# A change to a kernel

A Trainium2 kernel in Tile for eight cores. Each change is traced through the code before it is run; then its result is given, and at the end why.

## The inputs

From the reference program:

~~~python
kernel_name = 'mk_xattn_ffn_d1_seqx_r8_7ddd89'
~~~

The reference program's inputs, by name, type and shape, before any split over the cores:

~~~text
x: bfloat16 [64, 64, 256]
ctx_1024: bfloat16 [64, 64, 128]
L0_xattn_Wq: bfloat16 [256, 256]
L0_xattn_bq: bfloat16 [256]
L0_xattn_Wk: bfloat16 [128, 256]
L0_xattn_bk: bfloat16 [256]
L0_xattn_Wv: bfloat16 [128, 256]
L0_xattn_bv: bfloat16 [256]
L0_xattn_Wkv_dca: bfloat16 [128, 512]
L0_xattn_bkv_dca: bfloat16 [512]
L0_xattn_qn_w: bfloat16 [16]
L0_xattn_qn_b: bfloat16 [16]
L0_xattn_kn_w: bfloat16 [16]
L0_xattn_kn_b: bfloat16 [16]
L0_xattn_kn_dca_w: bfloat16 [16]
L0_xattn_kn_dca_b: bfloat16 [16]
L0_xattn_Wo: bfloat16 [256, 256]
L0_xattn_bo: bfloat16 [256]
L0_ffn_router_weight: bfloat16 [16, 256]
L0_ffn_e_bias: bfloat16 [16]
L0_ffn_w_up: bfloat16 [16, 256, 128]
L0_ffn_w_down: bfloat16 [16, 128, 256]
L0_ffn_shared_up: bfloat16 [256, 512]
L0_ffn_shared_down: bfloat16 [512, 256]
~~~

## The kernel

This version passes the check below.

~~~python
import numpy as np
import ml_dtypes
from concourse import bass, mybir
from concourse.libnrt import (
    PhysicalAddress,
    get_dma_mask_from_physical,
    logical_to_physical_core_id,
)
BF = mybir.dt.bfloat16
F32 = mybir.dt.float32
U32 = mybir.dt.uint32
ALU = mybir.AluOpType
ACT = mybir.ActivationFunctionType
AX = mybir.AxisListType.X
def input_shard_spec():
    ax = ("core_a", "core_b", "hbm")
    return {"x": (ax, None, None), "ctx_1024": (ax, None, None)}
def _consts():
    p = np.arange(128)
    ident = np.eye(128, dtype=np.float32)
    gblk = np.kron(np.eye(8), np.ones((16, 16))).astype(np.float32) / 16
    dsel = np.zeros((128, 2, 32), np.float32)
    rsel = np.zeros((128, 2, 128), np.float32)
    for j in range(32):
        g, cc, eo = (j >> 2) & 1, (j >> 1) & 1, j & 1
        for key in range(64):
            if (key >= 48) == bool(g):
                dsel[64 * eo + key, cc, j] = 1
                if j < 8:
                    rsel[j::32, cc, 64 * eo + key] = 1
    msk = np.zeros((128, 2, 256), np.float32)
    n = np.arange(256) % 64
    msk[0, 1] = n < 48
    msk[1, 1] = n >= 48
    msk[2, 0] = 1
    ca = np.concatenate([a.reshape(128, -1) for a in (ident, gblk, dsel, rsel, msk)], 1)
    cb = np.zeros((128, 6, 128), np.float32)
    for k in range(6):
        cb[k, k] = 1
    cb = cb.reshape(128, -1)
    iota = np.broadcast_to(np.arange(16, dtype=np.float32), (128, 16))
    lt = np.zeros((4, 4), np.float32)
    for g in range(4):
        for j in range(g):
            lt[g, j] = 1
    em = np.stack([(p % 32 < 16), (p % 32 >= 16)], 1).astype(np.float32)
    cf = np.concatenate([iota, np.broadcast_to(lt.reshape(1, 16), (128, 16)), em], 1)
    bf = ml_dtypes.bfloat16
    return ca.astype(bf), cb.astype(bf), np.ascontiguousarray(cf, np.float32)
BIAS = ((0, 0), (0, 0))
class _Plan:
    LAT = 190
    SAME = {"DVE": 130, "ACT": 60, "POOL": 100, "PE": 0, "SP": 0}
    def __init__(self, nbanks):
        self.ops, self.lw, self.rd, self.t0 = [], {}, {}, {}
        self.nbanks = nbanks
        self.bias = 0
    def given(self, key, t):
        self.t0[key] = t
    def op(self, engs, fn, r=(), w=(), mode=None, bonus=0, extra=0):
        i = len(self.ops)
        deps, ready = set(), 0
        for k in r:
            if k in self.lw:
                deps.add(self.lw[k])
            ready = max(ready, self.t0.get(k, 0))
            self.rd.setdefault(k, []).append(i)
        for k in w:
            if k in self.lw:
                deps.add(self.lw[k])
            ready = max(ready, self.t0.get(k, 0))
            deps.update(j for j in self.rd.get(k, []) if j != i)
            self.lw[k] = i
            self.rd[k] = []
        pts = [k for k in (*r, *w) if isinstance(k, _PT)]
        for p in pts:
            p.users.append(i)
        self.ops.append(dict(engs=engs, fn=fn, deps=deps, ready=ready, pts=set(pts), mode=mode, bonus=bonus + self.bias,
                             extra=extra))
        return i
    def schedule(self):
        n = len(self.ops)
        succ = [[] for _ in range(n)]
        for i, o in enumerate(self.ops):
            for d in o["deps"]:
                succ[d].append(i)
        pri = [0.0] * n
        for i in range(n - 1, -1, -1):
            o = self.ops[i]
            c = min(c for _, c in o["engs"]) + o["extra"]
            pri[i] = c + max([pri[j] + self.LAT for j in succ[i]], default=0)
        pri = [p + o["bonus"] for p, o in zip(pri, self.ops)]
        left = [len(o["deps"]) for o in self.ops]
        ready = {i for i in range(n) if left[i] == 0}
        free, mode = {}, None
        bank = [0.0] * self.nbanks
        held = {}
        fin, eng_of, order = [0.0] * n, [None] * n, []
        pleft = {}
        for i, o in enumerate(self.ops):
            for p in o["pts"]:
                pleft[p] = pleft.get(p, 0) + 1
        while ready:
            cand = []
            for i in ready:
                o = self.ops[i]
                best = None
                for e, c in o["engs"]:
                    st = max(free.get(e, 0), o["ready"])
                    for d in o["deps"]:
                        st = max(st, fin[d] + (self.SAME[e] if eng_of[d] == e else self.LAT))
                    if e == "PE" and o["mode"] != mode:
                        c = c + 105
                    new = [p for p in o["pts"] if p not in held]
                    if new:
                        fb = sorted(b for b in bank if b is not None)
                        if len(fb) < len(new):
                            st = None
                        else:
                            st = max(st, fb[len(new) - 1] + self.LAT)
                    if st is not None and (best is None or st + c < best[1]):
                        best = (st, st + c, e)
                if best:
                    cand.append((best, i))
            assert cand, "no bank free"
            t = min(c[0][0] for c in cand)
            (st, end, e), i = max((c for c in cand if c[0][0] <= t + 40), key=lambda c: pri[c[1]])
            o = self.ops[i]
            ready.discard(i)
            for p in sorted(o["pts"], key=id):
                if p not in held:
                    k = min((k for k in range(self.nbanks) if bank[k] is not None), key=lambda k: bank[k])
                    held[p] = k
                    p.bank = k
                    bank[k] = None
            if e == "PE":
                mode = o["mode"]
            free[e] = end
            fin[i] = end + o["extra"]
            eng_of[i] = e
            for p in o["pts"]:
                pleft[p] -= 1
                if pleft[p] == 0:
                    bank[held[p]] = end
            order.append((st, i, e, end))
            for j in succ[i]:
                left[j] -= 1
                if left[j] == 0:
                    ready.add(j)
        order.sort(key=lambda x: x[0])
        return order
class _ST:
    def __init__(self, make):
        self.make, self.t = make, None
    def __getitem__(self, k):
        if self.t is None:
            self.t = self.make()
        return self.t[k]
class _PT:
    def __init__(self, shape, dtype, name):
        self.shape, self.dtype, self.name = shape, dtype, name
        self.users, self.bank, self.t = [], None, None
    def __getitem__(self, k):
        return self.t[k]
def kernel(tc, ins, outs):
    from contextlib import ExitStack
    with ExitStack() as es:
        _body(tc, ins, outs, es)
def _body(tc, ins, outs, es):
    nc = tc.nc
    V, S, G, T, D = nc.vector, nc.scalar, nc.gpsimd, nc.tensor, nc.sync
    HANDLE = {"DVE": V, "ACT": S, "POOL": G, "PE": T, "SP": D}
    ap = lambda t: t[tuple(slice(None) for _ in t.shape)]
    A = lambda n: ap(ins["L0_xattn_" + n])
    Fw = lambda n: ap(ins["L0_ffn_" + n])
    ca_np, cb_np, cf_np = _consts()
    ca_d = nc.inline_tensor(ca_np, name="ca_c")
    cb_d = nc.inline_tensor(cb_np, name="cb_c")
    cf_d = nc.inline_tensor(cf_np, name="cf_c")
    cp = es.enter_context(tc.sbuf_pool(name="const", bufs=1))
    ps = es.enter_context(tc.psum_pool(name="ps", bufs=1))
    dp_ = es.enter_context(tc.tile_pool(name="dram", bufs=1, space=bass.MemoryType.DRAM))
    es.enter_context(tc.manual_schedule())
    def mm(out, lhsT, rhs, start=True, stop=True):
        T.matmul(out, lhsT, rhs, start=start, stop=stop, skip_group_check=True)
    def sb(shape, dt, name):
        return cp.tile(shape, dt, name=name)
    def cpy(e, out, in_):
        (e.copy if e is S else e.tensor_copy)(out=out, in_=in_)
    def rot(name, bufs=6):
        return _ST(lambda: cp.tile([128, 2, 256], BF, name=name, tag=name, bufs=bufs))
    NB = 8
    P = _Plan(NB)
    xt = sb([128, 4, 256], BF, "xt")
    ct = sb([128, 4, 128], BF, "ct")
    ca = sb([128, ca_np.shape[1]], BF, "ca")
    cb = sb([128, cb_np.shape[1]], BF, "cb")
    cf = sb([128, cf_np.shape[1]], F32, "cf")
    wq = sb([128, 2, 256], BF, "wq")
    wk = sb([128, 2, 256], BF, "wk")
    wd = sb([128, 512], BF, "wd")
    wo = sb([128, 2, 258], BF, "wo")
    R = sb([3, 2, 256], BF, "R")
    rr = sb([1, 512], BF, "rr")
    prm = sb([128, 4], BF, "prm")
    eb = sb([128, 16], BF, "eb")
    bo = sb([128, 256], BF, "bo")
    rw = sb([16, 256], BF, "rw")
    wup = sb([128, 16, 2, 128], BF, "wup")
    wdn = sb([128, 16, 256], BF, "wdn")
    shu = sb([128, 2, 512], BF, "shu")
    shd = sb([128, 4, 256], BF, "shd")
    junk = sb([128, 512], BF, "junk")
    ones = sb([128, 1], BF, "ones")
    eps5 = sb([128, 1], F32, "eps5")
    eps6 = sb([128, 1], F32, "eps6")
    ctm = sb([128, 8, 2, 64], BF, "ctm")
    ctd = sb([128, 8, 2, 64], BF, "ctd")
    bc = sb([128, 256], BF, "bc")
    recv = sb([128, 2, 8, 512], BF, "recv")
    vbd = [sb([128, 4, 8, 2, 16], BF, f"vbd{h}") for h in range(2)]
    mx = [sb([128, 2, 4, 32], BF, f"mx{h}") for h in range(2)]
    cwz = [sb([128, 256], BF, f"cwz{h}") for h in range(2)]
    cbb = [sb([128, 16, 256], BF, f"cbb{h}") for h in range(2)]
    osb = [sb([128, 512], BF, f"osb{h}") for h in range(2)]
    cwd = [dp_.tile([16, 256], BF, name=f"cwd{h}") for h in range(2)]
    row = lambda a: a.rearrange("(o n) -> o n", o=1)
    xf = ap(ins["x"]).rearrange("b t d -> (b t) d").rearrange("(t p) d -> p t d", p=128)
    cxf = ap(ins["ctx_1024"]).rearrange("b t d -> (b t) d").rearrange("(t p) d -> p t d", p=128)
    G.memset(R[:], 0.0)
    S.dma_start(out=ct[:], in_=cxf)
    D.dma_start(out=xt[:, 0:2], in_=xf[:, 0:2])
    S.dma_start(out=wk[:, 0], in_=A("Wk"))
    D.dma_start(out=ca[:], in_=ca_d[:, :])
    S.dma_start(out=wk[:, 1], in_=A("Wv"))
    D.dma_start(out=wq[:], in_=A("Wq").rearrange("(c p) n -> p c n", p=128))
    S.dma_start(out=wd[:], in_=A("Wkv_dca"))
    S.preload_act_table_set("natural_log_exp_and_others")
    D.dma_start(out=xt[:, 2:4], in_=xf[:, 2:4])
    G.dma_start(out=R[2:3, 0], in_=row(A("bq")))
    for i, nm in enumerate(("bk", "bv")):
        G.dma_start(out=rr[:, 256 * i:256 * i + 256], in_=row(A(nm)))
    G.dma_start(out=R[1:2], in_=A("bkv_dca").rearrange("(o t n) -> o t n", o=1, t=2))
    D.dma_start(out=cf[:], in_=cf_d[:, :])
    for i, nm in enumerate(("qn_w", "qn_b", "kn_w", "kn_dca_w")):
        D.dma_start(out=prm[:, i:i + 1],
                    in_=row(A(nm)).rearrange("o (n i) -> o n i", i=1).broadcast_to([8, 16, 1]))
    D.dma_start(out=bo[:], in_=A("bo").partition_broadcast(128))
    D.dma_start(out=wo[:, :, 0:256], in_=A("Wo").rearrange("(c p) n -> p c n", p=128))
    D.dma_start(out=rw[:], in_=Fw("router_weight"))
    D.dma_start(out=shu[:], in_=Fw("shared_up").rearrange("(p c) n -> p c n", c=2))
    D.dma_start(out=shd[:], in_=Fw("shared_down").rearrange("(k p) n -> p k n", p=128))
    D.dma_start(out=eb[:], in_=Fw("e_bias").partition_broadcast(128))
    D.dma_start(out=cb[:], in_=cb_d[:, :])
    for i in range(2):
        s8 = slice(8 * i, 8 * i + 8)
        D.dma_start(out=wup[:, s8], in_=Fw("w_up")[s8].rearrange("e (p c) n -> p e c n", c=2))
        D.dma_start(out=wdn[:, s8], in_=Fw("w_down")[s8].rearrange("e p n -> p e n"))
    for k, t in dict(xt0=2900, ct=3500, ca=4300, wk=5200, wq=5200, xt1=5500, wd=5800, R=4600, cf=6500, prm=8800,
                     bo=9400, wo=10200, rw=10800, shu=11800, shd=12600, eb=12000, cb=13500, wupA=15000, wdnA=16600,
                     wupB=18200, wdnB=19800).items():
        P.given(k, t)
    V.memset(ctm[:], 0.0)
    V.memset(ctd[:], 0.0)
    V.memset(bc[:], 0.0)
    V.memset(eps5[:], 1e-5)
    V.memset(eps6[:], 1e-6)
    V.memset(ones[:], 1.0)
    V.memset(junk[:], 0.0)
    for t in vbd + mx + cwz + [recv]:
        G.memset(t[:], 0.0)
    P.given("vbd0", 5000), P.given("vbd1", 6000), P.given("0:mx0", 6500), P.given("cwz0", 7000)
    ident = ca[:, 0:128]
    gblk = ca[:, 128:256]
    dsel = ca[:, 256:320].rearrange("p (k n) -> p k n", n=32)
    rsel = ca[:, 320:576].rearrange("p (k n) -> p k n", n=128)
    sel = cb[:].rearrange("p (e n) -> p e n", n=128)
    msk = ca[:, 576:1088].rearrange("p (q n) -> p q n", q=2)
    iota = cf[:, 0:16]
    ltm = cf[:, 16:32].rearrange("p (a b) -> p a b", a=4)
    em = cf[:, 32:34]
    CL = 0.56
    dv = lambda n, x=1, p=0: [("DVE", 68 + 1.042 * n / x + 58 * p)]
    ac = lambda n, sbuf=0, p=0: [("ACT", (n + (112 if sbuf else 61)) / 1.2 + 93 * p)]
    po = lambda n: [("POOL", 184 + 1.8 * n)]
    pe = lambda cols: [("PE", cols * CL)]
    op = P.op
    wqc = sb([128, 2, 256], BF, "wqc")
    wkc = sb([128, 256], BF, "wkc")
    wdc = sb([128, 256], BF, "wdc")
    wkv = wk[:].rearrange("p a (h t d) -> p (a h) t d", t=2, d=16)
    g16 = lambda a: a.rearrange("p (h d) -> p h d", d=16)
    def centre(dst, src, parts, n, nm, r, w):
        sm = sb([parts, n], F32, "sm" + nm)
        op(dv(256), lambda e: e.tensor_reduce(out=sm[:], in_=src, axis=AX, op=ALU.add), r=[r], w=["sm" + nm])
        op(dv(256), lambda e: e.scalar_tensor_tensor(
            out=dst, in0=sm[:].unsqueeze(2).broadcast_to([parts, n, 16]), scalar=-1.0 / 16, in1=src,
            op0=ALU.mult, op1=ALU.add), r=[r, "sm" + nm], w=[w])
    def ln1(h):
        x2 = xt[:, 2 * h:2 * h + 2]
        k = f"{h}:"
        st = sb([128, 2, 6], F32, f"st{h}")
        mv = sb([128, 2, 2], F32, f"mv{h}")
        rs = sb([128, 2], F32, f"rs{h}")
        xh = sb([128, 2, 256], BF, f"xh{h}")
        for t in range(2):
            op(dv(256), lambda e, t=t: e.bn_stats(out=st[:, t], in_=x2[:, t]), r=[f"xt{h}"], w=[k + f"st{t}"])
            op(dv(6), lambda e, t=t: e.bn_aggr(out=mv[:, t], in_=st[:, t]), r=[k + f"st{t}"], w=[k + "mv"])
        op(ac(2, 1, 1), lambda e: e.activation(rs[:], mv[:, :, 1], ACT.Ln, bias=eps5[:]), r=[k + "mv"], w=[k + "rs"])
        op(ac(2, 1), lambda e: e.activation(rs[:], rs[:], ACT.Exp, scale=-0.5), r=[k + "rs"], w=[k + "rs"])
        for t in range(2):
            op(dv(256, 4, 2), lambda e, t=t: e.tensor_scalar(xh[:, t], x2[:, t], mv[:, t, 0:1], rs[:, t:t + 1],
                                                             ALU.subtract, ALU.mult),
               r=[k + "mv", k + "rs", f"xt{h}"], w=[k + f"xh{t}"])
        return mv, xh
    lns = [ln1(0)]
    for c in range(2):
        centre(g16(wqc[:, c]), g16(wq[:, c]), 128, 16, f"q{c}", "wq", "wqc")
    centre(g16(wkc[:]), wkv[:, :, 0], 128, 16, "k", "wk", "wkc")
    centre(g16(wdc[:]), g16(wd[:, 0:256]), 128, 16, "d", "wd", "wdc")
    op(dv(512, 2), lambda e: e.tensor_copy(out=R[0:1].rearrange("o t (h d) -> o t h d", d=16),
                                           in_=rr[:].rearrange("o (h t d) -> o t h d", t=2, d=16)), r=["R"], w=["R0"])
    centre(g16(bc[0:3]), g16(R[:, 0]), 3, 16, "b", "R0", "bc")
    lns.append(ln1(1))
    for i in range(2):
        cps = _PT([128, 4, 64], BF, "cps")
        def tr(e, i=i, cps=cps):
            for t in range(2):
                T.transpose(cps[:, 2 * t:2 * t + 2].rearrange("p b k -> p (b k)"), ct[:, 2 * i + t], ident)
        op(pe(256), tr, r=["ct", "ca"], w=[cps])
        b4 = slice(4 * i, 4 * i + 4)
        for nm, dst, ks in (("m", ctm, slice(0, 48)), ("d", ctd, slice(48, 64))):
            for dup in range(2):
                op(dv(192, 2) + ac(192), lambda e, dst=dst, ks=ks, dup=dup, b4=b4, cps=cps: cpy(
                    e, dst[:, b4, dup, ks], cps[:, :, ks]), r=[cps], w=[f"ct{nm}{i}{dup}"])
    prf = sb([128, 4], F32, "prf")
    kw = sb([128, 2, 2], F32, "kw")
    op(dv(4), lambda e: e.tensor_copy(out=prf[:], in_=prm[:]), r=["prm"], w=["prf"])
    for i in range(2):
        op(dv(2), lambda e, i=i: e.tensor_scalar(kw[:, i], em, prf[:, 2 + i:3 + i], 0.25, ALU.mult, ALU.mult),
           r=["prf", "cf"], w=["kw"])
    identf = sb([128, 128], F32, "identf")
    op(dv(128, 2), lambda e: e.tensor_copy(out=identf[:], in_=ident), r=["ca"], w=["identf"])
    vcol = sb([128, 2], F32, "vcol")
    vc_ps = _PT([128, 2], F32, "vc_ps")
    def vcm(e):
        for c in range(2):
            mm(vc_ps[:, c:c + 1], R[0:2, 1, 128 * c:128 * c + 128], ones[0:2, 0:1])
    op(pe(100), vcm, r=["R0"], w=[vc_ps], mode="r")
    op(dv(2), lambda e: e.tensor_copy(out=vcol[:], in_=vc_ps[:]), r=[vc_ps], w=["vcol"])
    rwt = sb([128, 2, 16], BF, "rwt")
    rw_ps = _PT([128, 2, 16], BF, "rw_ps")
    def rwm(e):
        for c in range(2):
            T.transpose(rw_ps[:, c], rw[:, c::2], ident[0:16, 0:16])
    op(pe(100), rwm, r=["rw", "ca"], w=[rw_ps], mode="r")
    op(dv(32), lambda e: e.tensor_copy(out=rwt[:], in_=rw_ps[:]), r=[rw_ps], w=["rwt"])
    mbo = sb([128, 1], F32, "mbo")
    mcw = sb([128, 2], F32, "mcw")
    op(dv(256), lambda e: e.tensor_reduce(out=mbo[:], in_=bo[:], axis=AX, op=ALU.add), r=["bo"], w=["mbo"])
    op(po(1), lambda e: e.tensor_scalar(mbo[:], mbo[:], 1.0 / 256, None, ALU.mult), r=["mbo"], w=["mbo"])
    op(dv(512), lambda e: e.tensor_reduce(out=mcw[:], in_=wo[:, :, 0:256], axis=AX, op=ALU.add), r=["wo"], w=["mcw"])
    op(dv(2), lambda e: e.tensor_scalar(wo[:, :, 256], mcw[:], 1.0 / 256, None, ALU.mult), r=["mcw"], w=["wom"])
    op(dv(2), lambda e: e.scalar_tensor_tensor(out=wo[:, :, 257], in0=mcw[:], scalar=1.0 / 256, in1=wo[:, :, 256],
                                               op0=ALU.mult, op1=ALU.subtract), r=["mcw", "wom"], w=["wom"])
    RS = [slice(32 * r, 32 * r + 32) for r in range(4)]
    def attention(h):
        b0 = 4 * h
        K = lambda n: f"{h}:{n}"
        t_ = lambda shape, dt, n: sb([128] + shape, dt, f"{n}_{h}")
        x2 = xt[:, 2 * h:2 * h + 2]
        mv, xh = lns[h]
        xc = t_([2, 256], F32, "xc")
        mxb = t_([2], F32, "mxb")
        op(po(512), lambda e: e.tensor_tensor(out=xc[:], in0=x2, in1=bo[:].unsqueeze(1).broadcast_to([128, 2, 256]),
                                              op=ALU.add), r=[f"xt{h}", "bo"], w=[K("xc0")])
        op(po(2), lambda e: e.tensor_scalar(mxb[:], mv[:, :, 0], mbo[:], None, ALU.add), r=[K("mv"), "mbo"], w=[K("mxb")])
        for t in range(2):
            op(po(256), lambda e, t=t: e.tensor_scalar(xc[:, t], xc[:, t], mxb[:, t:t + 1], None, ALU.subtract),
               r=[K("xc0"), K("mxb")], w=[K(f"xc{t}x")])
        xT = t_([2, 256], BF, "xT")
        xps = _PT([128, 2, 256], BF, "xps")
        for t in range(2):
            def f(e, t=t):
                for c in range(2):
                    T.transpose(xps[:, c, 128 * t:128 * t + 128], xh[:, t, 128 * c:128 * c + 128], ident)
            op(pe(256), f, r=[K(f"xh{t}"), "ca"], w=[xps])
        op(ac(512) + dv(512, 2), lambda e: cpy(e, xT[:], xps[:]), r=[xps], w=[K("xT")])
        qp, kp = _PT([128, 2, 256], F32, "qp"), _PT([128, 2, 256], F32, "kp")
        cm = ctm[:, b0:b0 + 4, 0, 0:48]
        cd = ctd[:, b0:b0 + 4, 0, 48:64]
        def f(e):
            for c in range(2):
                cs = slice(128 * c, 128 * c + 128)
                kv4 = kp[:, c].rearrange("p (b k) -> p b k", k=64)
                mm(kp[:, c], bc[:, cs], msk[:, 1], True, False)
                mm(kv4[:, :, 0:48], wkc[:, cs], cm, False, False)
                mm(kv4[:, :, 48:64], wdc[:, cs], cd, False, True)
        op(pe(1024), f, r=[f"ctm{h}0", f"ctd{h}0", "wkc", "wdc", "bc", "ca"], w=[kp])
        def f(e):
            for c in range(2):
                cs = slice(128 * c, 128 * c + 128)
                mm(qp[:, c], wqc[:, 0, cs], xT[:, 0], True, False)
                mm(qp[:, c], wqc[:, 1, cs], xT[:, 1], False, False)
                mm(qp[:, c], bc[:, cs], msk[:, 0], False, True)
        op(pe(1536), f, r=[K("xT"), "wqc", "bc", "ca"], w=[qp])
        sq, cpd, rst = {}, {}, {}
        for nm, src in (("k", kp), ("q", qp)):
            sq[nm], cpd[nm] = t_([2, 256], BF, nm + "sq"), t_([2, 256], BF, nm + "sb")
            op(ac(512), lambda e, d=sq[nm], src=src: e.activation(d[:], src[:], ACT.Square), r=[src], w=[K(nm + "sq")])
            op(dv(512) + ac(512), lambda e, d=cpd[nm], src=src: cpy(e, d[:], src[:]), r=[src], w=[K(nm + "sb")])
            vp = _PT([128, 2, 256], F32, "vp" + nm)
            lv = t_([2, 256], F32, "lv" + nm)
            rst[nm] = t_([2, 256], BF, "rst" + nm)
            def f(e, vp=vp, s=sq[nm]):
                for c in range(2):
                    mm(vp[:, c], gblk, s[:, c])
            op(pe(512), f, r=[K(nm + "sq"), "ca"], w=[vp])
            op(ac(512, 0, 1), lambda e, lv=lv, vp=vp: e.activation(lv[:], vp[:], ACT.Ln, bias=eps6[:]), r=[vp],
               w=[K("lv" + nm)])
            op(ac(512, 1), lambda e, lv=lv, d=rst[nm]: e.activation(d[:], lv[:], ACT.Exp, scale=-0.5),
               r=[K("lv" + nm)], w=[K("rst" + nm)])
        kz = t_([2, 4, 64], BF, "kz")
        kk = t_([2, 4, 2, 64], BF, "kk")
        qn = t_([2, 256], BF, "qn")
        op(dv(512, 2), lambda e: e.tensor_tensor(out=kz[:].rearrange("p c b k -> p c (b k)"), in0=cpd["k"][:],
                                                 in1=rst["k"][:], op=ALU.mult), r=[K("ksb"), K("rstk")], w=[K("kz")])
        for eo in range(2):
            for i, ks in ((0, slice(0, 48)), (1, slice(48, 64))):
                op(dv(384 if i == 0 else 128, 4, 1), lambda e, eo=eo, i=i, ks=ks: e.tensor_scalar(
                    kk[:, :, :, eo, ks], kz[:, :, :, ks], kw[:, i, eo:eo + 1], None, ALU.mult),
                   r=[K("kz"), "kw"], w=[K(f"kk{eo}{i}")])
        KK = [K(f"kk{eo}{i}") for eo in range(2) for i in range(2)]
        op(dv(512, 2), lambda e: e.tensor_tensor(out=qn[:], in0=cpd["q"][:], in1=rst["q"][:], op=ALU.mult),
           r=[K("qsb"), K("rstq")], w=[K("qn0")])
        op(dv(512, 4, 2), lambda e: e.tensor_scalar(qn[:], qn[:], prf[:, 0:1], prf[:, 1:2], ALU.mult, ALU.add),
           r=[K("qn0"), "prf"], w=[K("qn")])
        for b2 in range(2):
            vps = _PT([128, 2, 256], F32, "vps")
            def f(e, b2=b2, vps=vps):
                for b in range(2):
                    lm = ctm[:, b0 + 2 * b2 + b].rearrange("p a k -> p (a k)")
                    ld = ctd[:, b0 + 2 * b2 + b].rearrange("p a k -> p (a k)")
                    mm(vps[:, b].rearrange("p (h d) -> p h d", d=16), lm, wkv[:, :, 1], True, False)
                    mm(vps[:, b], ld, wd[:, 256:512], False, True)
            op(pe(1024), f, r=[f"ctm{h}0", f"ctm{h}1", f"ctd{h}0", f"ctd{h}1", "wk", "wd"], w=[vps])
            for eo in range(2):
                hs = slice(64 * eo, 64 * eo + 64)
                op(ac(256) + dv(256), lambda e, b2=b2, vps=vps, eo=eo, hs=hs: cpy(
                    e, vbd[h][hs, 2 * b2:2 * b2 + 2, :, eo],
                    vps[:].rearrange("p b (h e d) -> p b h e d", e=2, d=16)[hs, :, :, eo]),
                   r=[vps], w=[f"vbd{h}"] if False else [K(f"vbd{b2}{eo}")])
        for rp in range(2):
            stt = [_PT([128, 2, 2, 128], F32, "stt") for k in range(2)]
            def f(e, rp=rp, stt=stt):
                for b in range(4):
                    for c in range(2):
                        for k in range(2):
                            rs_ = RS[2 * rp + k]
                            mm(stt[k][64 * (b % 2):64 * (b % 2) + 64, b // 2, c], qn[rs_, c, 64 * b:64 * b + 64],
                               kk[rs_, c, b].rearrange("p e k -> p (e k)"))
            op(pe(1100), f, r=[K("qn")] + KK, w=stt, mode="r")
            for k in range(2):
                for g, ks in ((0, slice(0, 48)), (1, slice(48, 64))):
                    op(dv(384 if g == 0 else 128), lambda e, k=k, g=g, ks=ks, rp=rp, stt=stt: e.tensor_reduce(
                        out=mx[h][:, :, 2 * rp + k, 4 * g:4 * g + 4],
                        in_=stt[k][:].rearrange("p t c (e k) -> p t c e k", e=2)[:, :, :, :, ks].rearrange(
                            "p t c e k -> p t (c e) k"), axis=AX, op=ALU.max),
                       r=[stt[k]], w=[K(f"mx{rp}{k}{g}")])
        MX = [K(f"mx{a}{b}{c}") for a in range(2) for b in range(2) for c in range(2)]
        mps = _PT([128, 2, 128], BF, "mps")
        mT = t_([256], BF, "mT")
        def f(e):
            for t in range(2):
                T.transpose(mps[:, t], mx[h][:, t].rearrange("p r k -> p (r k)"), ident)
        op(pe(256), f, r=MX, w=[mps])
        def f(e):
            src = mps[:].rearrange("p t n -> p (t n)")
            if e is S:
                S.mul(mT[:], src, -1.0)
            else:
                e.tensor_scalar(mT[:], src, -1.0, None, ALU.mult)
        op(dv(256, 2) + ac(256), f, r=[mps], w=[K("mT")])
        pT = [t_([2, 256], BF, f"pT{r}") for r in range(4)]
        pn = [t_([2, 256], BF, f"pn{r}") for r in range(4)]
        for rp in range(2):
            st = [_PT([128, 2, 4, 64], F32, "sc") for k in range(2)]
            def f(e, rp=rp, st=st):
                for c in range(2):
                    for b in range(4):
                        for k in range(2):
                            rs_ = RS[2 * rp + k]
                            mm(st[k][:, c, b], kk[rs_, c, b].rearrange("p e k -> p (e k)"),
                               qn[rs_, c, 64 * b:64 * b + 64], c == 0 and b == 0, False)
            op(pe(512), f, r=[K("qn")] + KK, w=st, mode="r")
            def f(e, rp=rp, st=st):
                for c in range(2):
                    for k in range(2):
                        rs_ = RS[2 * rp + k]
                        mm(st[k][:, c].rearrange("p b k -> p (b k)"), rsel[rs_, c], mT[rs_, :], False, True)
            op(pe(512), f, r=[K("mT")], w=st, mode="r")
            for k in range(2):
                op(ac(512), lambda e, k=k, st=st, rp=rp: e.activation(
                    pT[2 * rp + k][:], st[k][:].rearrange("p c b k -> p c (b k)"), ACT.Exp),
                   r=[st[k]], w=[K(f"pT{2 * rp + k}")])
        dp = _PT([128, 256], F32, "dp")
        ld_ = t_([256], F32, "ld")
        rd = t_([256], BF, "rd")
        def f(e):
            for c in range(2):
                for r in range(4):
                    mm(dp[RS[r]], dsel[:, c], pT[r][:, c], c == 0, c == 1)
        op(pe(512), f, r=[K(f"pT{r}") for r in range(4)], w=[dp], mode="c")
        op(ac(256), lambda e: e.activation(ld_[:], dp[:], ACT.Ln), r=[dp], w=[K("ld")])
        op(ac(256, 1), lambda e: e.activation(rd[:], ld_[:], ACT.Exp, scale=-1.0), r=[K("ld")], w=[K("rd")])
        for rp in range(2):
            rb = [_PT([128, 2, 256], F32, "rb") for k in range(2)]
            def f(e, rp=rp, rb=rb):
                for c in range(2):
                    for k in range(2):
                        rs_ = RS[2 * rp + k]
                        mm(rb[k][:, c], rsel[rs_, c], rd[rs_, :])
            op(pe(512), f, r=[K("rd")], w=rb, mode="r")
            for k in range(2):
                op(dv(512), lambda e, r=2 * rp + k, b=rb[k]: e.tensor_tensor(out=pn[r][:], in0=pT[r][:], in1=b[:],
                                                                            op=ALU.mult),
                   r=[rb[k], K(f"pT{2 * rp + k}")], w=[K(f"pn{2 * rp + k}")])
        cT = _PT([128, 2, 4, 64], F32, "cT")
        def f(e):
            for c in range(2):
                for b in range(4):
                    for r in range(4):
                        mm(cT[RS[r], c, b], vbd[h][:, b, 4 * c + r].rearrange("p e d -> p (e d)"),
                           pn[r][:, c, 64 * b:64 * b + 64])
        op(pe(600), f, r=[K(f"pn{r}") for r in range(4)] + [K(f"vbd{a}{b}") for a in range(2) for b in range(2)],
           w=[cT], mode="c")
        chi = t_([2, 256], BF, "chi")
        clo = t_([2, 256], BF, "clo")
        for c in range(2):
            op(ac(256, 0, 1), lambda e, c=c: e.activation(chi[:, c], cT[:, c].rearrange("p b k -> p (b k)"),
                                                          ACT.Identity, bias=vcol[:, c:c + 1]),
               r=[cT, "vcol"], w=[K(f"chi{c}")])
            op(dv(256, 1, 1), lambda e, c=c: e.scalar_tensor_tensor(
                out=clo[:, c], in0=cT[:, c].rearrange("p b k -> p (b k)"), scalar=vcol[:, c:c + 1], in1=chi[:, c],
                op0=ALU.add, op1=ALU.subtract), r=[cT, K(f"chi{c}"), "vcol"], w=[K(f"clo{c}")])
        x1c = t_([2, 256], F32, "x1c")
        x1m = t_([2, 256], F32, "x1m")
        ym, msm, ssq = t_([2], F32, "ym"), t_([2], F32, "msm"), t_([2], F32, "ssq")
        sqj = t_([256], BF, "sqj")
        tp = _PT([128, 2, 256], F32, "tp")
        yps = []
        for t in range(2):
            ts = slice(128 * t, 128 * t + 128)
            yp = _PT([128, 258], F32, "yp")
            for c in range(2):
                op(pe(258), lambda e, c=c, ts=ts, yp=yp: mm(yp[:], chi[:, c, ts], wo[:, c], c == 0, False),
                   r=[K(f"chi{c}"), "wom"], w=[yp])
            yps.append(yp)
        for t in range(2):
            ts = slice(128 * t, 128 * t + 128)
            yp = yps[t]
            for c in range(2):
                op(pe(258), lambda e, c=c, ts=ts, yp=yp: mm(yp[:], clo[:, c, ts], wo[:, c], False, c == 1),
                   r=[K(f"clo{c}"), "wom"], w=[yp])
            op(dv(2), lambda e, t=t, yp=yp: e.tensor_reduce(out=ym[:, t:t + 1], in_=yp[:, 256:258], axis=AX, op=ALU.add),
               r=[yp], w=[K(f"ym{t}")])
            op(dv(256, 1, 1), lambda e, t=t, yp=yp: e.scalar_tensor_tensor(
                out=x1c[:, t], in0=yp[:, 0:256], scalar=ym[:, t:t + 1], in1=xc[:, t],
                op0=ALU.subtract, op1=ALU.add), r=[yp, K(f"ym{t}"), K(f"xc{t}x")], w=[K(f"x1c{t}")])
            def f(e, t=t, ts=ts):
                for c in range(2):
                    T.transpose(tp[:, c, ts], x1c[:, t, c::2], identf[:])
            op(pe(1024), f, r=[K(f"x1c{t}"), "identf"], w=[tp])
            op(ac(256, 1, 2), lambda e, t=t: e.activation(sqj[:], x1c[:, t], ACT.Square, accum_out=ssq[:, t:t + 1]),
               r=[K(f"x1c{t}")], w=[K(f"ssq{t}"), K("sqj")])
        op(po(2), lambda e: e.tensor_tensor(out=msm[:], in0=ym[:], in1=mxb[:], op=ALU.add),
           r=[K("ym0"), K("ym1"), K("mxb")], w=[K("msm")])
        for t in range(2):
            op(po(256), lambda e, t=t: e.tensor_scalar(x1m[:, t], x1c[:, t], msm[:, t:t + 1], None, ALU.add),
               r=[K(f"x1c{t}"), K("msm")], w=[K(f"x1m{t}")])
        xhi, xlo = t_([2, 256], BF, "xhi"), t_([2, 256], BF, "xlo")
        op(ac(512) + dv(512), lambda e: cpy(e, xhi[:], tp[:]), r=[tp], w=[K("xhi")])
        op(dv(512), lambda e: e.tensor_tensor(out=xlo[:], in0=tp[:], in1=xhi[:], op=ALU.subtract),
           r=[tp, K("xhi")], w=[K("xlo")])
        lr, rs2, nrs = t_([2], F32, "lr"), t_([2], F32, "rs2"), t_([2], F32, "nrs")
        op(ac(2, 1, 1), lambda e: e.activation(lr[:], ssq[:], ACT.Ln, bias=eps5[:], scale=1.0 / 256),
           r=[K("ssq0"), K("ssq1")], w=[K("lr")])
        op(ac(2, 1), lambda e: e.activation(nrs[:], lr[:], ACT.Exp, scale=-0.5), r=[K("lr")], w=[K("rstd")])
        op(po(2), lambda e: e.tensor_scalar(nrs[:], nrs[:], -1.0, None, ALU.mult), r=[K("rstd")], w=[K("nrs")])
        op(ac(2, 1), lambda e: e.activation(rs2[:], lr[:], ACT.Exp, scale=-1.0), r=[K("lr")], w=[K("rs2")])
        lp = _PT([128, 2, 16], F32, "lp")
        def f(e):
            for t in range(2):
                ts = slice(128 * t, 128 * t + 128)
                n = 0
                for src in (xhi, xlo):
                    for c in range(2):
                        mm(lp[:, t], src[:, c, ts], rwt[:, c], n == 0, n == 3)
                        n += 1
        op(pe(800), f, r=[K("xhi"), K("xlo"), "rwt"], w=[lp])
        w = lambda shape, nm, dt=F32: t_(shape, dt, nm)
        sc = w([2, 16], "sc")
        for t in range(2):
            op(ac(16, 0, 1), lambda e, t=t: e.activation(sc[:, t], lp[:, t], ACT.Exp, scale=nrs[:, t:t + 1]),
               r=[lp, K("nrs")], w=[K("sc")])
        last = [K("sc")]
        def dve(n, fn, cost=None):
            op([("DVE", cost)] if cost else dv(n), fn, r=[K("chain")] + last, w=[K("chain")])
        dve(32, lambda e: e.tensor_scalar(sc[:], sc[:], 1.0, None, ALU.add))
        dve(32, lambda e: e.reciprocal(sc[:], sc[:]), 269)
        s = w([2, 4, 4], "s")
        dve(32, lambda e: e.tensor_tensor(out=s[:].rearrange("p t g k -> p t (g k)"), in0=sc[:],
                                          in1=eb[:].unsqueeze(1).broadcast_to([128, 2, 16]), op=ALU.add))
        pr = w([8, 6], "pr")
        sg = s[:].rearrange("p t g k -> p (t g) k")
        dve(24, lambda e: e.tensor_tensor(out=pr[:, :, 0:3], in0=sg[:, :, 0:3], in1=sg[:, :, 1:4], op=ALU.add))
        dve(16, lambda e: e.tensor_tensor(out=pr[:, :, 3:5], in0=sg[:, :, 0:2], in1=sg[:, :, 2:4], op=ALU.add), 60)
        dve(8, lambda e: e.tensor_tensor(out=pr[:, :, 5:6], in0=sg[:, :, 0:1], in1=sg[:, :, 3:4], op=ALU.add), 60)
        gs = w([2, 4], "gs")
        dve(48, lambda e: e.tensor_reduce(out=gs[:].rearrange("p t g -> p (t g)"), in_=pr[:], axis=AX, op=ALU.max))
        gt, ge = w([2, 4, 4], "gt"), w([2, 4, 4], "ge")
        sh = [128, 2, 4, 4]
        oth = lambda: gs[:].unsqueeze(2).broadcast_to(sh)
        own = lambda: gs[:].unsqueeze(3).broadcast_to(sh)
        dve(32, lambda e: e.tensor_tensor(out=gt[:], in0=oth(), in1=own(), op=ALU.is_gt))
        dve(32, lambda e: e.tensor_tensor(out=ge[:], in0=oth(), in1=own(), op=ALU.is_equal), 60)
        dve(32, lambda e: e.tensor_tensor(out=ge[:], in0=ge[:], in1=ltm.unsqueeze(1).broadcast_to(sh), op=ALU.mult))
        dve(32, lambda e: e.tensor_tensor(out=gt[:], in0=gt[:], in1=ge[:], op=ALU.add))
        cnt = w([2, 4], "cnt")
        dve(32, lambda e: e.tensor_reduce(out=cnt[:], in_=gt[:], axis=AX, op=ALU.add))
        ms = w([2, 4, 4], "ms")
        dve(32, lambda e: e.scalar_tensor_tensor(out=ms[:], in0=cnt[:].unsqueeze(3).broadcast_to(sh), scalar=1.5,
                                                 in1=s[:], op0=ALU.is_lt, op1=ALU.mult))
        m8, i8 = w([2, 8], "m8"), w([2, 8], "i8", U32)
        mst = lambda t: ms[:, t].rearrange("p g k -> p (g k)")
        for t in range(2):
            dve(16, lambda e, t=t: e.max(out=m8[:, t], in_=mst(t)))
        for t in range(2):
            dve(16, lambda e, t=t: e.max_index(out=i8[:, t], in_max=m8[:, t], in_values=mst(t)))
        fi = w([2, 2], "fi")
        dve(4, lambda e: e.tensor_copy(out=fi[:], in_=i8[:, :, 0:2]))
        eq = w([2, 2, 16], "eq")
        sh2 = [128, 2, 2, 16]
        dve(64, lambda e: e.tensor_tensor(out=eq[:], in0=iota.unsqueeze(1).unsqueeze(1).broadcast_to(sh2),
                                          in1=fi[:].unsqueeze(3).broadcast_to(sh2), op=ALU.is_equal))
        wt = w([2, 16], "wt")
        dve(32, lambda e: e.tensor_tensor(out=wt[:], in0=eq[:, :, 0], in1=eq[:, :, 1], op=ALU.add))
        dve(32, lambda e: e.tensor_tensor(out=wt[:], in0=wt[:], in1=sc[:], op=ALU.mult))
        dn = w([2], "dn")
        dve(32, lambda e: e.tensor_reduce(out=dn[:], in_=wt[:], axis=AX, op=ALU.add))
        dve(2, lambda e: e.tensor_scalar(dn[:], dn[:], 1e-20, None, ALU.add))
        dve(2, lambda e: e.reciprocal(dn[:], dn[:]), 85)
        cw = w([2, 16], "cw", BF)
        dve(32, lambda e: e.tensor_tensor(out=cw[:], in0=wt[:], in1=dn[:].unsqueeze(2).broadcast_to([128, 2, 16]),
                                          op=ALU.mult))
        cwp = _PT([16, 256], BF, "cwp")
        def f(e):
            for t in range(2):
                T.transpose(cwp[:, 128 * t:128 * t + 128], cw[:, t], ident)
        op(pe(128), f, r=[K("chain"), "ca"], w=[cwp])
        op(dv(256, 2) + ac(256), lambda e: cpy(e, cwz[h][0:16, :], cwp[:]), r=[cwp], w=[K("cwz")])
        op([("SP", 750)], lambda e: e.dma_start(out=cwd[h][:], in_=cwz[h][0:16, :]), r=[K("cwz")], w=[K("cwd")], extra=1500)
        for k in range(2):
            op([("SP", 750)], lambda e, es_=slice(6 + 5 * k, 11 + 5 * k): e.dma_start(
                out=cbb[h][:, es_].rearrange("p e n -> p (e n)"),
                in_=cwd[h][es_].rearrange("e n -> (e n)").partition_broadcast(128)),
               r=[K("cwd")], w=[K(f"cbb{k}")], extra=2300 + 1000 * k)
        return xhi, x1m, rs2
    def ffn(h, xhi, x1m, rs2):
        K = lambda n: f"{h}:{n}"
        acc = _PT([128, 2, 256], F32, "acc")
        first = [True]
        downs = []
        for i, shared in [(0, True), (1, True)] + [(i, False) for i in range(8)]:
            nm = f"{'s' if shared else 'e'}{i}_{h}"
            hp = _PT([128, 2, 256], F32, "hp")
            def f(e, hp=hp, i=i, shared=shared):
                for e2 in range(2):
                    j = 2 * i + e2
                    for c in range(2):
                        wt = shu[:, c, 128 * j:128 * j + 128] if shared else wup[:, j, c]
                        mm(hp[:, e2], wt, xhi[:, c], c == 0, c == 1)
            op(pe(1024), f, r=[K("xhi"), "shu" if shared else "wup" + "AB"[i // 4]], w=[hp])
            r = rot("r_")
            a = rot("a_")
            def f(e, r=r, hp=hp):
                if e is S:
                    S.activation(r[:], hp[:], ACT.Relu)
                else:
                    e.tensor_scalar(r[:], hp[:], 0.0, None, ALU.max)
            op(ac(512) + dv(512), f, r=[hp], w=["r" + nm])
            src = r
            if not shared:
                rc = rot("rc_")
                if i < 3:
                    cbp = _PT([128, 2, 256], F32, "cbp")
                    def f(e, cbp=cbp, i=i):
                        for e2 in range(2):
                            mm(cbp[:, e2], sel[:, 2 * i + e2], cwz[h][:])
                    op(pe(512), f, r=[K("cwz"), "cb"], w=[cbp])
                    op(dv(512), lambda e, rc=rc, r=r, cbp=cbp: e.tensor_tensor(out=rc[:], in0=r[:], in1=cbp[:],
                                                                              op=ALU.mult),
                       r=[cbp, "r" + nm], w=["rc" + nm])
                else:
                    op(dv(512, 2) + po(512), lambda e, rc=rc, r=r, i=i: e.tensor_tensor(
                        out=rc[:], in0=r[:], in1=cbb[h][:, 2 * i:2 * i + 2], op=ALU.mult),
                       r=["r" + nm, K("cbb0"), K("cbb1")][:2 if i < 5 else 3], w=["rc" + nm])
                src = rc
            op(dv(512, 2) + po(512), lambda e, a=a, r=r, src=src: e.tensor_tensor(out=a[:], in0=r[:], in1=src[:],
                                                                                op=ALU.mult),
               r=["r" + nm] + ([] if shared else ["rc" + nm]), w=["a" + nm])
            def f(e, a=a, i=i, shared=shared):
                for e2 in range(2):
                    j = 2 * i + e2
                    wt = shd[:, j] if shared else wdn[:, j]
                    for t in range(2):
                        mm(acc[:, t], a[:, e2, 128 * t:128 * t + 128], wt, first[0], False)
                        first[0] = False
            op(pe(1024), f, r=["a" + nm, "shd" if shared else "wdn" + "AB"[i // 4]], w=[acc])
        for t in range(2):
            op(dv(256, 1, 1), lambda e, t=t: e.scalar_tensor_tensor(
                out=osb[h][:, 256 * t:256 * t + 256], in0=acc[:, t], scalar=rs2[:, t:t + 1],
                in1=x1m[:, t], op0=ALU.mult, op1=ALU.add), r=[acc, K("rs2"), K(f"x1m{t}")], w=[K(f"osb{t}")])
        return P.lw[K("osb1")]
    at, done = [], []
    for h in range(2):
        P.bias = BIAS[h][0]
        at.append(attention(h))
        P.bias = BIAS[h][1]
        done.append(ffn(h, *at[h]))
    def send(h, cc):
        for arm in tc.SwitchCoreId([mybir.EngineType.Pool]):
            rank = arm.logical % 8
            if rank == 0:
                if h == 0:
                    cc.wait_entry_barrier(synchronizes=[recv[:]])
                cc.wait_inc(cc.sems[h], 80, acquire=[recv[:, h]])
            else:
                tgt = logical_to_physical_core_id(arm.logical - rank, arm.node_id_4, trn_type="TRN2")
                pa = PhysicalAddress.from_phys(tgt, node_id=arm.node_id_4)
                mask = get_dma_mask_from_physical(arm.pa.phys, tgt)
                cc.remote_dma(recv[:, h, rank], osb[h][:], remote_sem=cc.sems[h], pid=pa.pnc,
                              routing_id=pa.rid, dma_engine_mask=mask)
    def store(h):
        out = ap(outs[0]).rearrange("b t d -> (b t) d").rearrange("(r h t p) d -> p h r t d", h=2, t=2, p=128)
        for t in range(2):
            cs = slice(256 * t, 256 * t + 256)
            eng = (D, S)[t]
            eng.dma_start(out=out[:, h, 0, t], in_=osb[h][:, cs])
            eng.dma_start(out=out[:, h, 1:8, t], in_=recv[:, h, 1:8, cs])
    order = P.schedule()
    t_done = [next(end for _, i, _, end in order if i == d) for d in done]
    print("plan", t_done, {e: round(sum(en - st for st, _, e2, en in order if e2 == e)) for e in HANDLE})
    def emit(lo, hi):
        for st, i, e, end in order:
            if lo <= st < hi:
                o = P.ops[i]
                for p in sorted(o["pts"], key=lambda p: p.bank):
                    if p.t is None:
                        p.t = ps.tile(p.shape, p.dtype, name=p.name, tag=f"b{p.bank}")
                o["fn"](HANDLE[e])
    cut = t_done[0] + 1500
    emit(-1, cut)
    with tc.collective(replica_groups=[list(range(8))], shared_outs=[recv[:]], sems=2) as cc:
        send(0, cc)
        emit(cut, 1e12)
        send(1, cc)
    store(0)
    store(1)
~~~

## The check

Each version is built for the chip and then run in the instruction-level simulator with its race detector on. The run must end, and the outputs must be finite and agree with the reference within bounds. A version can fail by a data race, a semaphore race, a deadlock, NaN or inf, wrong values, a read of memory that it has not written, or a refusal by the build. The simulator fills memory that was never written with NaN and refuses most reads of bytes that still belong to an earlier tile. Tile gives a tile its slot at its first write; tiles of one tag take their slots in the order in which the code first writes them, while other ready work may be reordered; a deadlock over slots is found when the kernel is built. The race detector takes semaphore waits and drains, with what follows from them, as order. Queue order serves between TensorE's matmuls and transposes, except in the row-tile case below; on another engine it does not order a compute instruction's write after an earlier compute instruction's read, whatever the distance. It also counts as data races, when nothing orders them, two engines on one PSUM bank and 32-partition quadrant, reads included; two matmuls from different row tiles of one tiling mode into one bank and quadrant; and two Pool instructions in which different Q7 cores both read or both write the same 16 partitions, the cores being counted from each operand's start partition. A wait on an engine's compute instruction covers its earlier compute instructions. Most reads of SBUF or PSUM bytes last written under another tensor's name are refused, padding included.

## Change 1, to the kernel above

~~~diff
--- before.py
+++ after.py
@@ -47,7 +47,7 @@
     cf = np.concatenate([iota, np.broadcast_to(lt.reshape(1, 16), (128, 16)), em], 1)
     bf = ml_dtypes.bfloat16
     return ca.astype(bf), cb.astype(bf), np.ascontiguousarray(cf, np.float32)
-BIAS = ((0, 0), (0, 0))
+BIAS = ((6000, 6000), (0, 0))
 class _Plan:
     LAT = 190
     SAME = {"DVE": 130, "ACT": 60, "POOL": 100, "PE": 0, "SP": 0}
~~~

### Trace

1. The diff has one hunk. `BIAS = ((0, 0), (0, 0))` becomes `((6000, 6000), (0, 0))`. It sets `P.bias` while `attention(0)` and `ffn(0)` are recorded, so each of those ops gains 6000 in `pri`. Indirectly touched: emission order, engine choice, the PSUM tags `b0`..`b7`, and the order of first writes under `r_`, `a_`, `rc_` (`bufs=6`). No shape, index or semaphore count changes.

2. Can the order break a dependence? `st` is at least `fin[d]` plus a latency, costs are positive, and `order.sort` is by start. A consumer therefore always follows its recorded producers. Unkeyed reads (`ident` in the `mps` transpose, the memsets of `mx`, `vbd`, `cwz`) were all written before `emit`. In `ffn`, i=3..4 read `cbb` 6..9, inside `slice(6, 11)`; i=5 reads 10 and 11 and waits for both keys. Closed.

3. Can a PSUM tag be rewritten early? A bank returns at `bank[held[p]] = end` and the next holder starts at that plus `LAT`, so all users of the old tile are emitted first. `first[0]` is read at emission, but every down op writes `acc`, so these stay in the order s0, s1, e0..e7. Values do not depend on the bias. Closed.

4. Can the planner run out of banks? `acc`, `tp` and `xps` can be held while waiting for other work, a few per half. `hp`, `kp`, `qp` and score banks drain without needing a new bank. Eight stuck holders are not evident; the assert looks safe.

5. Do the six-slot tags appear in the plan? No: `_ST` objects have no key in `r`, `w` or `pts`; only strings such as `"r" + nm` are keyed, unique per pair. The planner may therefore start an `r_` write while its slot is still owned. For half 0 the first six writes of `r_` are those of s0, s1 and e0..e3, then come e4..e7. The first six take all slots; e4 and e5 reuse those of s0 and s1, free after `a` of s0 and s1; e6 needs e0's slot, which its `rc` and `a` must first release.

6. When does e0 release? `rc` e0 needs `cbp`, hence `cwz`, hence the routing chain. After `xhi` come `xlo` (about 600 ns), `lp` (800 x 0.56 = 448), an Exp, then about 30 chained `dve` ops at roughly 100 ns plus the 130 of `SAME`: about 7 us. `cwz` arrives near 9 to 10 us after `xhi`, and `a` e0 about 1.5 us later.

7. When is `r` e6 planned? `hp` needs only `xhi` and weights. Each is 1024 x 0.56 = 573 ns, and `r` on ACT is 573/1.2 = 478. Nine pairs plus two shared downs and `lp` are about 6.8 us of PE. With 6000 added, these beat most half-1 attention work of lower priority when both are ready, so `r` e6 can be planned several microseconds before `a` e0.

8. Is the wait on e0's slot harmless? If ACT merely waited while DVE finished the chain, yes. However, `tc.manual_schedule()` keeps the emitted order, and the engine queue is FIFO. Behind `r` e6 on ACT the planner places half-1 work: `Square`, `Ln`, `Exp` of `rstk`, `rstq`, `pT`. Their DVE consumers (`kz`, `qn`, `pn`) are placed into the 130 ns gaps of the half-0 chain, ahead of `rc` e0. Then DVE waits for ACT, ACT waits for the slot, and the slot waits for DVE's later `rc` e0. If `r` e6 itself is given to DVE, as `ac(512) + dv(512)` allows, it blocks the chain directly.

9. Why need the old bias not do this? With zero bias, half-1 attention ops carry a longer remaining path than half-0 `hp`, so they go first and both halves advance nearly together. In half 1's own chain there is no later half behind the blocked write. The bias makes half 1 lag, leaving ACT-to-DVE attention work in the critical window. The exact plan cannot be computed by hand, so this is likely, not certain.

10. Collective part: `cut = t_done[0] + 1500` still follows `osb0`; rank 0 alone waits for the arrivals on Pool. 80 is 5 x 16 while seven ranks send; the builder's accounting of `wait_inc` is not shown, and the change does not touch it. `recv` use is unchanged.

11. Weighing: data, banks and the collective stay ordered. The only exposed resource is the unmodelled six-slot rotation, whose e6 write is pulled ahead of e0's release with half-1 work queued behind it. The forecast is a slot cycle found at the build; a pass remains possible if the plan happens to keep half-1 consumers off DVE in that window.

Verdict before the run: it deadlocks (chance of passing: 42 in 100).

### Result

The version deadlocked.

~~~text
concourse.bass_interp.DeadlockException: Deadlock detected!
Tile r__985 (needed by I-986, InstActivation from kernel.py::688) is waiting for a slot of tag 'r_' (without tag= or offset=, a tile's tag is its name) of pool 'const' (bufs=6); all of that tag's slots are held by r__820, r__866, r__915, r__951, r__962, r__971.
If the tiles on a line above must be live at the same time, raise bufs= for their tag or give some of them another tag.
Core 0, ins I-994, InstActivation from kernel.py::604 deadlocked waiting for instruction I-986, InstActivation from kernel.py::688 to start in instruction I-994
Core 0, ins I-996, InstActivation from kernel.py::604 deadlocked waiting for instruction I-994, InstActivation from kernel.py::604 to start in instruction I-996
Core 0, ins I-1004, InstActivation from kernel.py::688 deadlocked waiting for instruction I-996, InstActivation from kernel.py::604 to start in instruction I-1004
Core 0, ins I-1004, InstActivation from kernel.py::688 deadlocked waiting for instruction I-986, InstActivation from kernel.py::688 to start in instruction I-1004
Core 0, ins I-1005, InstTensorScalarPtr from kernel.py::609 deadlocked waiting for instruction I-996, InstActivation from kernel.py::604 to complete in instruction I-1005
Core 0, ins I-1005, InstTensorScalarPtr from kernel.py::609 deadlocked waiting for instruction I-994, InstActivation from kernel.py::604 to complete in instruction I-1005
Core 0, ins I-1006, InstReciprocal from kernel.py::652 deadlocked waiting for instruction I-1005, InstTensorScalarPtr from kernel.py::609 to start in instruction I-1006
Core 0, ins I-1007, InstReciprocal from kernel.py::610 deadlocked waiting for instruction I-1005, InstTensorScalarPtr from kernel.py::609 to complete in instruction I-1007
Core 0, ins I-1007, InstReciprocal from kernel.py::610 deadlocked waiting for instruction I-996, InstActivation from kernel.py::604 to complete in instruction I-1007
Core 0, ins I-1007, InstReciprocal from kernel.py::61
~~~

## Trying a fix

Step 8 found this cycle: I-986 needs r__985 and blocks ACT. The blocked half-1 work is sc (I-994, I-996), whose DVE reader I-1005 stands before I-1006, likely half 0's dn reciprocal. A repair needs r_ slots for all 20 writes, keeping the biased plan.

~~~diff
--- before.py
+++ after.py
@@ -682,5 +682,5 @@
                         mm(hp[:, e2], wt, xhi[:, c], c == 0, c == 1)
             op(pe(1024), f, r=[K("xhi"), "shu" if shared else "wup" + "AB"[i // 4]], w=[hp])
-            r = rot("r_")
+            r = rot("r_", 20)
             a = rot("a_")
             def f(e, r=r, hp=hp):
~~~

Ten relu tiles per half make 20, so no first write under r_ can wait for a slot, and the planner's order stays the same. The 14 extra slots cost 14 KiB per partition; a count of the printed tiles gives roughly 196 KiB of about 208. The tags a_ and rc_ keep six slots and could hide a second cycle, but their tiles are released soon after their writes, so a pass is likely. Chance of passing: 77 in 100.

The patched version passed the check.

The run confirms that 20 `r_` slots remove this cycle, that the pool fits and that six slots serve `a_` and `rc_` in this plan; it was not run on a chip. It does not show that all 20 are needed, as the try says; fewer may do. With them the printed tiles come to about 191 KiB per partition, not 196. The message names no half, but I-1006 is the `dn` reciprocal and stands before I-1007, the `sc` reciprocal that follows I-1005; within one half the order is the other way, so the two belong to different halves, and under the bias the one behind is half 1. The patch cures the fault, keeps `BIAS` and gives up 14 KiB per partition. `a_` and `rc_` stay unmodelled for other plans.

## Why change 1 failed

A tile first written under a full tag waits for a release, and under `tc.manual_schedule()` its engine holds everything emitted behind that write. `rot` tiles appear in none of `r`, `w` and `pts`, so `_Plan` never counts their slots. Nothing in the code protected the relu writes before the change: with zero bias the emitted order happened to fit six.

On a chip. The build stops while the instructions are being ordered, so no program exists and nothing reaches a chip.

The trace in hindsight. Steps 5 to 8 decided it: unmodelled six-slot tags, a relu on ACT waiting for a slot, ACT work behind it, and a DVE consumer ahead of the releasing `rc`. Step 8 listed `Square`, `Ln` and other Exps; the run shows the `sc` Exps and the add after them.

Step 6 is false in "about 30 chained `dve` ops": there are 25, so at its own 230 ns about 5.8 us, not "about 7 us".

Step 9's account of the zero-bias order was a guess, not run. Step 8's reliance on `tc.manual_schedule()` keeping order rested on the unseen builder; the message agrees. Step 4's doubt is settled: planning finished, so the bank assert did not fire. Its claim that score banks drain without needing a new bank is false for the `sc` tiles in PSUM: their first op needs only `qn` and `kk`, and they are then held until `mT`, which needs a bank for `mps`.

Step 10 is false in that rank 0 waits "on Pool": `cc.wait_inc` as called here only declares the coming count and holds no engine, and it is the later accesses to `recv`, such as the stores, that wait. Its count of 80 was not reached in the failing build; the patched version passed the check with it.

To carry over. When a priority change reorders a hand-made plan emitted under manual scheduling, check each rotating tag the planner does not model: whether a write that needs a slot is emitted, on an in-order engine, ahead of work that the slot's releasing reader depends on.
